# A change to a kernel

A Trainium2 kernel in raw Bass. Each change is traced through the code before it is run; then its result is given, and at the end why.

## The inputs

From the reference program:

~~~python
kernel_name = 'mk_seq_preln_d1_jaxref_r8_dc0886'
_drawn_inputs = setup_inputs
def setup_inputs(seed: int=0):
    np.random.seed(seed)
    _w = jnp.asarray
    def _L0_attn_setup():
        import jax, jax.numpy as jnp
        import numpy as np
        B, L, D = (2, 256, 128)
        H, HD = (16, 64)
        LD = 32
        key = jax.random.key(seed)
        ks = jax.random.split(key, 6)
        s = lambda fan_in: 1.0 / np.sqrt(fan_in)
        x_bld = jax.random.normal(ks[0], (B, L, D), dtype=jnp.float32)
        Wq = jax.random.normal(ks[1], (D, H, HD), dtype=jnp.float32) * s(D)
        Wkv_down = jax.random.normal(ks[2], (D, LD), dtype=jnp.float32) * s(D)
        Wk_up = jax.random.normal(ks[3], (LD, H, HD), dtype=jnp.float32) * s(LD)
        Wv_up = jax.random.normal(ks[4], (LD, H, HD), dtype=jnp.float32) * s(LD)
        Wout = jax.random.normal(ks[5], (H, HD, D), dtype=jnp.float32) * s(H * HD)
        return {'x_bld': x_bld, 'Wq': Wq, 'Wkv_down': Wkv_down, 'Wk_up': Wk_up, 'Wv_up': Wv_up, 'Wout': Wout}
    _L0_attn_in = _L0_attn_setup()
    def _L0_ffn_setup():
        import jax, jax.numpy as jnp
        import numpy as np
        TEMPERATURE = 0.5
        CAPACITY_FACTOR = 1.25
        TOP_K = 1
        key = jax.random.key(seed)
        ks = jax.random.split(key, 5)
        B, S, D, H, E = (4, 256, 128, 256, 8)
        s = 0.02
        return {'x': jax.random.normal(ks[0], (B, S, D), jnp.float32), 'gate_w': jax.random.normal(ks[1], (E, D), jnp.float32) * s, 'gate_b': jnp.zeros((E,), jnp.float32), 'rms_w': jnp.ones((E,), jnp.float32), 'w1': jax.random.normal(ks[2], (E, D, H), jnp.float32) * s, 'b1': jnp.zeros((E, H), jnp.float32), 'w2': jax.random.normal(ks[3], (E, H, D), jnp.float32) * s, 'b2': jnp.zeros((E, D), jnp.float32)}
    _L0_ffn_in = _L0_ffn_setup()
    _d = {'L0_attn_x_bld': _L0_attn_in['x_bld'], 'L0_attn_Wq': _L0_attn_in['Wq'], 'L0_attn_Wkv_down': _L0_attn_in['Wkv_down'], 'L0_attn_Wk_up': _L0_attn_in['Wk_up'], 'L0_attn_Wv_up': _L0_attn_in['Wv_up'], 'L0_attn_Wout': _L0_attn_in['Wout'], 'L0_ffn_gate_w': _L0_ffn_in['gate_w'], 'L0_ffn_gate_b': _L0_ffn_in['gate_b'], 'L0_ffn_rms_w': _L0_ffn_in['rms_w'], 'L0_ffn_w1': _L0_ffn_in['w1'], 'L0_ffn_b1': _L0_ffn_in['b1'], 'L0_ffn_w2': _L0_ffn_in['w2'], 'L0_ffn_b2': _L0_ffn_in['b2']}
    _x0 = _d['L0_attn_x_bld']
    _d['L0_attn_x_bld'] = jax.random.normal(jax.random.fold_in(jax.random.key(seed), 1), (32, 256, 128), dtype=_x0.dtype)
    del _x0
    return _d
def setup_inputs(seed=0):
    import zlib
    import numpy as np
    out = dict(_drawn_inputs(seed))
    spreads = {'L0_ffn_gate_b': (0.0, 0.1),
     'L0_ffn_rms_w': (1.0, 0.2),
     'L0_ffn_b1': (0.0, 0.1),
     'L0_ffn_b2': (0.0, 0.1)}
    factors = {}
    for name, (base, spread) in spreads.items():
        noise = np.random.default_rng([zlib.crc32(name.encode()), seed]).standard_normal(out[name].shape)
        drawn = base * np.exp(spread * noise) if base else spread * noise
        out[name] = jnp.asarray(drawn.astype(out[name].dtype))
    for name, factor in factors.items():
        out[name] = (out[name] * factor).astype(out[name].dtype)
    return out
~~~

## The kernel

This version passes the check below. Parts that the changes do not touch are left out, as marked.

~~~python
import concourse.bass as bass
from concourse import mybir
from contextlib import ExitStack
def preln_block(nc, x, Wq, Wkv, Wk_up, Wv_up, Wout, gate_w, gate_b, rms_w, w1, b1, w2, b2, out):
    F32, F32R, BF16 = mybir.dt.float32, mybir.dt.float32r, mybir.dt.bfloat16
    ALU, ACT, AX = mybir.AluOpType, mybir.ActivationFunctionType, mybir.AxisListType
    B, L, D = x.shape
    _, H, HD = Wq.shape
    C = Wkv.shape[1]
    E, _, FH = w1.shape
    P = 128
    G = P // C
    NG = H // G
    QT = L // P
    NT = B * QT
    NBUF = 3
    PR = 6
    HC = E * FH // P
# ... lines 19 to 24 stand in the diff
    PG = G * L + G * P
    assert QT == 2 and D == P and B % NBUF == 2
    x_tiles = x.rearrange("b (s p) d -> p (b s) d", p=P)
    out_tiles = out.rearrange("b (s p) d -> p (b s) d", p=P)
    keep = ExitStack()
    with keep:
        def sem(name):
            return keep.enter_context(nc.semaphore(name))
        def sb(name, shape, dt=F32, ctx=keep):
            return ctx.enter_context(nc.sbuf_tensor(name, shape, dt))
        X = sb("X", [P, NT, D])
        stats = sb("stats", [P, NT, 6])
        mv = sb("mv", [P, NT, 2])
        std = sb("std", [P, NT])
        rstd = sb("rstd", [P, NT])
# ... lines 40 to 46 stand in the diff
        with ExitStack() as a:
# ... lines 48 to 54 stand in the diff
            q_lo = sb("q_lo", [P, NG, L], F32R, a)
            nmax = sb("nmax", [P, H, QT], F32, a)
            m_hi = sb("m_hi", [H * QT, P], F32R, a)
            m_lo = sb("m_lo", [H * QT, P], F32R, a)
            O = sb("O", [P, NG, L], F32, a)
            On = sb("On", [P, NG, L], F32, a)
            rden = sb("rden", [P, L], F32, a)
            rdb = sb("rdb", [P, NG, L], F32, a)
            wq_sb = Pr[0][:, 0:H * HD]
            wk_sb = Pr[1][0:C, 0:H * HD]
            wv_sb = Pr[2][0:C, 0:H * HD]
            wo_sb = Pr[3][:, 0:H * HD].rearrange("p (g o) -> p g o", o=D)
            wqT = Pr[4][:, 0:H * HD].rearrange("p (g d) -> p g d", d=D)
            wkvT = Pr[5][:, 0:H * C].rearrange("p (v g c) -> p v g c", v=2, c=C)
            wlat = sb("wlat", [P, 3, C], F32, a)
            A = sb("A", [P, H, C], F32, a)
            Wvo = sb("Wvo", [P, NG, D], F32, a)
# ... lines 72 to 83 stand in the diff
            q_stacked = [sem(f"q_stacked{i}") for i in range(NBUF)]
# ... lines 85 to 91 stand in the diff
                for u in range(NBUF):
                    step(u, 0, u, 3)
                with eng.Fori(1, B // NBUF - 1) as r:
                    for u in range(NBUF):
                        step(r * NBUF + u, r, u, 3)
                for i in range(B - 2 - NBUF, B):
                    step(i, i // NBUF, i % NBUF, min(3, B - 1 - i))
            def later(b, k):
                return not isinstance(b, int) or b >= k
            def turn(r, u, k):
                return r + (u + k) // NBUF, (u + k) % NBUF
            with nc.Block() as block:
                @block.sync
                def _(sp):
# ... lines 106 to 108 left out
                    sp.dma_start(X[:, 0:16, :], x_tiles[:, 0:16, :]).then_inc(x_in[0], 16)
                    sp.dma_start(wo_sb, Wout.rearrange("(g a) k o -> (a k) g o", a=2)).then_inc(wo_in, 16)
                    for n in range(1, 4):
                        sp.dma_start(X[:, 16 * n:16 * n + 16, :], x_tiles[:, 16 * n:16 * n + 16, :]).then_inc(x_in[n], 16)
                    sp.dma_start(w1_raw[:, :, :], w1.rearrange("e d f -> d e f")).then_inc(ffn_in, 16)
                    sp.dma_start(w2_sb[:, :, :], w2.rearrange("e (a p) d -> p (e a) d", p=P)).then_inc(ffn_in, 16)
                    def stack_q(b, r, u):
                        sp.wait_ge(q_lo_done, 2 * b + 2)
                        for j in range(G):
                            for k, src in enumerate((q_hi, q_lo, q_hi)):
                                sp.dma_start(Qs[u][k * C:(k + 1) * C, j::G, :].bitcast(F32),
                                             src[j * C:(j + 1) * C, :, :].bitcast(F32)).then_inc(q_stacked[u], 16)
# ... lines 121 to 131 left out
                        if ahead:
                            stack_m(i + 1, *turn(r, u, 1))
                    batches(sp, step)
                    sp.wait_ge(ffn_in, 32)
                @block.gpsimd
                def _(pool):
# ... lines 138 to 147 stand in the diff
                    pool.affine_select(out=one_t[:, :, :], in_=one_t[:, :, :], compare_op=ALU.is_ge, fill=0.0, base=0,
                                       pattern=[[-W, NG], [1, C]], channel_multiplier=0).then_inc(masks_set, 1)
                    pool.wait_ge(masks_set, 1)
                    pool.affine_select(out=one_t[:, :, :], in_=one_t[:, :, :], compare_op=ALU.is_ge, fill=0.0, base=W - 1,
# ... lines 152 to 167 stand in the diff
                        if later(b, 1):
                            pool.wait_ge(out_ready, b)
                        pool.tensor_tensor(On[:, :, :], O[:, :, :], rdb[:, :, :], ALU.mult).then_inc(on_done, 1)
                    def step(i, r, u, ahead):
                        for t in range(NG):
# ... lines 173 to 178 stand in the diff
                def _(act):
                    act.dma_start(wlat[:, 0, :], Wkv).then_inc(lat_in, 16)
                    act.dma_start(wlat[:, 1, :], Wkv).then_inc(lat_in, 16)
                    act.dma_start(wlat[:, 2, :], Wkv).then_inc(lat_in, 16)
                    act.wait_ge(wT_ready, 1)
                    act.activation(wqT, SB_[:, 0:2, :].rearrange("p a (g d) -> p (a g) d", d=D), ACT.Copy).then_inc(wT_copied, 1)
                    act.activation(wkvT, SB_[:, 2, :].rearrange("p (v g c) -> p v g c", v=2, c=C), ACT.Copy).then_inc(wT_copied, 1)
                    act.wait_ge(Awvo_ready, 1)
                    for s in range(2):
                        act.activation(A[:, :, :].rearrange("p (g a) c -> p g a c", a=2)[:, :, s, :],
                                       SA[:, s, 0:H // 2 * C].rearrange("p (g c) -> p g c", c=C),
                                       ACT.Copy, scale=float(HD) ** -0.5)
                    for j in range(G):
# ... lines 192 to 200 stand in the diff
                    def high_latents(b, u):
                        act.wait_ge(lat_ready, b + 1)
                        act.activation(Ls[u][0:KS, :], banks[0][0:KS, 0:L], ACT.Copy)
                        act.activation(Ln[u][:, :, :].rearrange("p s c -> p (s c)"), banks[0][:, L:L + QT * C],
                                       ACT.Copy).then_inc(lat_hi_done, 1)
                    def high_queries(b, before):
                        if before is not None:
                            act.wait_ge(q_stacked[before[1]], 16 * 3 * G * (before[0] + 1))
# ... lines 209 to 212 left out
                    def copy_o(b, t):
                        act.wait_ge(o_ready, NG * b + t + 1)
                        if later(b, 1):
                            act.wait_ge(on_done, b)
                        act.activation(O[:, t, :], banks[int(t != 1)][:, 0:L], ACT.Copy).then_inc(o_copied, 1)
                    def exps(b, t, u):
                        act.wait_ge(scoresT_ready, NG * b + t + 1)
                        if t >= 2 and later(b, 1):
# ... lines 221 to 227 stand in the diff
                    copy_xT(1)
                    high_latents(1, 1)
                    high_queries(1, (0, 0))
                    def step(i, r, u, ahead):
                        if ahead >= 2:
                            copy_xT(i + 2)
                        exps(i, 0, u)
                        if ahead >= 2:
                            high_latents(i + 2, (u + 2) % NBUF)
# ... lines 237 to 242 left out
                        exps(i, 3, u)
                        copy_o(i, 2)
                        copy_o(i, 3)
                    batches(act, step)
                @block.vector
                def _(dve):
# ... lines 249 to 265 stand in the diff
                        for s in range(QT):
                            n = bass.ds(b * QT + s, 1)
                            ins = dve.tensor_scalar(xn[:, s, :], X[:, n, :].rearrange("p o d -> p (o d)"),
                                                    mv[:, n, 0:1].rearrange("p o d -> p (o d)"), rstd[:, n],
                                                    ALU.subtract, ALU.mult)
                        ins.then_inc(xn_ready, 1)
                    def low_latents(b, u):
                        dve.wait_ge(lat_hi_done, b + 1)
                        dve.tensor_tensor(Ls[u][2 * C:KS, :], banks[0][2 * C:KS, 0:L], Ls[u][2 * C:KS, :].bitcast(F32),
# ... lines 275 to 281 left out
                    def maxima(b, t):
                        dve.wait_ge(scores_ready, NG * b + t + 1)
                        if t == 0 and later(b, 1):
                            dve.wait_ge(mT_ready, b)
                        dve.tensor_reduce(nmax[:, G * t:G * t + G, 0], SA[:, 0, :].rearrange("p (j k) -> p j k", k=P),
                                          axis=AX.X, op=ALU.max, negate=True)
                        dve.tensor_reduce(nmax[:, G * t:G * t + G, 1], SA[:, 1:3, :].rearrange("p a (j k) -> p (a j) k", k=L),
                                          axis=AX.X, op=ALU.max, negate=True).then_inc(max_done, 1)
                    def split_max(b, r, u):
                        dve.wait_ge(mT_ready, b + 1)
                        if later(b, 1):
# ... lines 293 to 297 left out
                    def invert_sums(b):
                        dve.wait_ge(d_ready, b + 1)
                        if later(b, 1):
                            dve.wait_ge(rdb_done, b)
                        dve.reciprocal(rden[:, :], banks[0][:, 0:L]).then_inc(rden_done, 1)
                    def spread_sums(b):
                        dve.wait_ge(rden_done, b + 1)
                        if later(b, 1):
                            dve.wait_ge(on_done, b)
                        dve.sem_inc(shuffles_begun, 1)
                        for t in range(NG):
                            ins = dve.stream_shuffle(rdb[:, t, :], rden[:, :], [C // NG * t] * 32)
                        ins.then_inc(rdb_done, 1)
                    def residual(b):
# ... lines 312 to 317 stand in the diff
                    for b in range(2):
                        low_latents(b, b)
                        low_queries(b)
                    normalize(2)
                    for t in range(NG):
                        maxima(0, t)
                    split_max(0, 0, 0)
                    def step(i, r, u, ahead):
                        if later(i, 1):
                            invert_sums(i - 1)
                        for t in range(NG):
                            if ahead:
                                maxima(i + 1, t)
                            if t == 0 and later(i, 1):
                                spread_sums(i - 1)
                            if t == 0 and ahead >= 2:
                                low_latents(i + 2, (u + 2) % NBUF)
                            if t == 1 and ahead >= 2:
                                low_queries(i + 2)
                        if later(i, 1):
# ... lines 338 to 344 stand in the diff
                    spread_sums(B - 1)
                    residual(B - 1)
                @block.tensor
                def _(pe):
                    pe.wait_ge(consts, 1)
                    pe.wait_ge(wq_in, 16)
                    for g in range(H // 2):
                        pe.transpose(SB_[:, g // 4, g % 4 * D:g % 4 * D + D], wq_sb[:, g * P:g * P + P], ident[:, :])
                    pe.wait_ge(wk_in, 32)
                    for v, w in enumerate((wk_sb, wv_sb)):
                        for g in range(H // 2):
                            at = (v * H // 2 + g) * C
                            ins = pe.transpose(SB_[:, 2, at:at + C], w[:, g * P:g * P + P], ident[0:C, 0:C])
# ... lines 358 to 360 left out
                    for h in range(H):
                        g, s = h // 2, h % 2
                        rows = slice(HD * s, HD * s + HD)
                        pe.matmul(SA[:, s, g * C:g * C + C], wqT[rows, g, :], wkvT[rows, 0, g, :], start=True, stop=True)
                    for h in range(H):
                        g, s, t, j = h // 2, h % 2, h // G, h % G
                        rows = slice(HD * s, HD * s + HD)
                        ins = pe.matmul(banks[s][C * j:C * j + C, t * D:t * D + D], wkvT[rows, 1, g, :], wo_sb[rows, g, :],
# ... lines 369 to 379 left out
                    def latents(b):
                        pe.wait_ge(xT_copied, b + 1)
                        pe.matmul(banks[0][0:KS, 0:L], wlat[:, :, :].rearrange("p k c -> p (k c)"), xnT[:, :], start=True, stop=True)
                        for s in range(QT):
                            ins = pe.matmul(banks[0][:, L + s * C:L + s * C + C], xnT[:, s * P:s * P + P], wlat[:, 0, :],
                                            start=True, stop=True)
                        ins.then_inc(lat_ready, 1)
                    def queries(b, k):
                        for t in range(2 * k, 2 * k + 2):
                            ins = pe.matmul(banks[1 - k][:, t % 2 * L:t % 2 * L + L],
                                            A[:, G * t:G * t + G, :].rearrange("p h c -> p (h c)"), xnT[:, :], start=True, stop=True)
                        ins.then_inc(q_ready, 1)
                    def scores(b, t, u):
                        pe.matmul(SA[:, 0, :], ident_b[:, :], mask[:, :, :].rearrange("p j k -> p (j k)"), start=True, stop=False,
                                  skip_group_check=True)
                        for a_ in range(2):
                            pe.matmul(SA[:, 1 + a_, :].rearrange("p (j k) -> p j k", k=L)[:, :, P:L], ident_b[:, :],
                                      mask[:, 0:2, :], start=True, stop=False, skip_group_check=True)
                        for j in range(G):
                            h = G * t + j
                            pe.matmul(SA[:, 0, j * P:j * P + P], Qs[u][0:KS, h, 0:P], Ls[u][0:KS, 0:P],
                                      start=False, stop=True, skip_group_check=True)
                            ins = pe.matmul(SA[:, 1 + j // 2, j % 2 * L:j % 2 * L + L], Qs[u][0:KS, h, P:L], Ls[u][0:KS, :],
                                            start=False, stop=True, skip_group_check=True)
                        ins.then_inc(scores_ready, 1)
                    def scores_T(b, t, u):
                        K = KS + 2
                        for a_ in range(2):
                            h = G * t + 2 * a_
                            pe.matmul(SB_[:, a_, :], Ls[u][0:K, 0:P], Qs[u][0:K, h:h + 2, :].rearrange("p h q -> p (h q)"),
                                      start=True, stop=True)
                        pe.matmul(SB_[:, 2, :], Ls[u][0:K, P:L], Qs[u][0:K, G * t:G * t + G, P:L],
                                  start=True, stop=True).then_inc(scoresT_ready, 1)
                    def parts(u, t):
                        p = Pr[(4 * u + t) % PR]
                        for j in range(G):
                            yield 0, j, p[:, j * L:j * L + L], slice(0, L)
                        for j in range(G):
                            yield 1, j, p[:, G * L + j * P:G * L + j * P + P], slice(P, L)
                    def weigh(b, t, u, bank):
                        pe.wait_ge(masked, NG * b + t + 1)
                        for s, j, p, q in parts(u, t):
                            ins = pe.matmul(bank[C * j:C * j + C, q], Ln[u][:, s, :], p, start=(s == 0), stop=(s == 1),
                                            skip_group_check=True)
# ... lines 424 to 433 stand in the diff
                        for s in range(QT):
                            for t in range(NG):
                                ins = pe.matmul(bank[:, s * D:s * D + D], On[:, t, s * P:s * P + P], Wvo[:, t, :],
                                                start=(t == 0), stop=(t == NG - 1))
                        ins.then_inc(out_ready, 1)
                    def transpose_max():
# ... lines 440 to 449 left out
                    pe.wait_ge(q_stacked[0], 16 * 3 * G)
                    for t in range(NG):
# ... lines 452 to 454 left out
                    pe.wait_ge(max_done, NG)
                    pe.wait_ge(q_lo_done, 4)
                    transpose_max()
                    def step(i, r, u, ahead):
                        r1, u1 = turn(r, u, 1)
                        for t in range(NG):
                            if ahead:
                                if t == 0:
                                    pe.wait_ge(q_stacked[u1], 16 * 3 * G * (r1 + 1))
                                pe.wait_ge(max_done, NG * (i + 1) + t)
                                scores(i + 1, t, u1)
                            if t == 0:
                                if later(i, 1):
# ... lines 468 to 471 left out
                            if t > 0 or later(i, 1):
                                pe.wait_ge(exp_done, NG * i + t)
# ... lines 474 to 476 left out
                            if t == 1 and ahead >= 2:
                                if later(i, 1):
                                    pe.wait_ge(o_copied, NG * i)
# ... lines 480 to 484 left out
                            if t == 2:
                                if ahead >= 2:
                                    pe.wait_ge(q_lo_done, 2 * i + 5)
                                else:
                                    pe.wait_ge(o_copied, NG * i)
# ... lines 490 to 493 left out
                            if t == 3:
                                pe.wait_ge(o_copied, NG * i + 1)
                                weigh(i, 2, u, banks[1])
                                pe.wait_ge(o_copied, NG * i + 2)
                                if later(i, 1):
                                    project(i - 1, banks[0])
                        pe.wait_ge(o_copied, NG * i + 3)
                        if ahead:
                            pe.wait_ge(max_done, NG * (i + 2))
                            transpose_max()
                        if later(i, 1):
# ... lines 505 to 512 left out
        with ExitStack() as f:
# ... lines 514 to 518 left out
            gw = sb("gw", [E, D], F32, f)
# ... lines 520 to 522 left out
            b2_rows = sb("b2_rows", [E, D], F32, f)
            ones = sb("ones", [E, P], F32, f)
            gate_bc = sb("gate_bc", [P, 2, E], F32, f)
            b2_bc = sb("b2_bc", [P, D], F32, f)
            mv2 = [sb(f"mv2_{u}", [P, CT, 2], F32, f) for u in range(2)]
            var_eps = sb("var_eps", [P, CT], F32, f)
            rstd2 = [sb(f"rstd2_{u}", [P, CT], F32, f) for u in range(2)]
            half = sb("half", [P, CT], F32, f)
            euler = sb("euler", [P, CT * E], F32, f)
            xn2 = sb("xn2", [P, CT, D], F32, f)
# ... lines 533 to 535 left out
            lg = sb("lg", [P, CT, E], F32, f)
            lg2 = sb("lg2", [P, CT, E], F32, f)
            ms = sb("ms", [P, CT], F32, f)
            rms = sb("rms", [P, CT], F32, f)
            z = sb("z", [P, CT, E], F32, f)
            ez = sb("ez", [P, CT, E], F32, f)
            zmax = sb("zmax", [P, CT], F32, f)
            g = sb("g", [P, CT], F32, f)
            norm = [sb(f"norm{u}", [P, CT], F32, f) for u in range(2)]
            y = [sb(f"y{u}", [P, CT, D], F32, f) for u in range(2)]
            bank_xT, bank_lg = SB_[:, 0, :], SB_[:, 1, :]
            b1_in, b1_done, gw_in, b2_in, f_consts = sem("b1_in"), sem("b1_done"), sem("gw_in"), sem("b2_in"), sem("f_consts")
            gwT_ready, w1h_done, w_done, gwh_done, bc_ready, bc_done = [sem(n_) for n_ in
                ("gwT_ready", "w1h_done", "w_done", "gwh_done", "bc_ready", "bc_done")]
            st2 = sb("st2", [P, CT, 6], F32, f)
            st2_done, aggrs_begun = sem("st2_done"), sem("aggrs_begun")
            fv = sem("fv")
            var_done, rstd2_done, xn2_done, xT2_ready, xhi_done, xlo_done = [sem(n_) for n_ in
# ... lines 554 to 561 stand in the diff
                    step(c, 0, c, True)
                with eng.Fori(1, NC // 2 - 1) as r:
                    for u in range(2):
                        step(2 * r + u, r, u, True)
                for c in range(NC - 2, NC):
                    step(c, c // 2, c % 2, c + 1 < NC)
            def after(c, k):
                return not isinstance(c, int) or c >= k
            with nc.Block() as block:
                @block.sync
                def _(sp):
# ... lines 573 to 577 left out
                    def step(c, r, u, more):
                        sp.wait_ge(y_done, c + 1)
                        sp.dma_start(out_tiles[:, bass.ds(c * CT, CT), :], y[u][:, :, :]).then_inc(stored[u], 16)
# ... lines 581 to 584 left out
                def _(pool):
# ... lines 586 to 589 left out
                    def rsqrt_var(c, u):
                        pool.wait_ge(var_done, c + 1)
                        pool.tensor_tensor(rstd2[u][:, :], var_eps[:, :], half[:, :], ALU.pow).then_inc(rstd2_done, 1)
                    def gates(c):
                        pool.wait_ge(ms_done, c + 1)
                        pool.tensor_tensor(rms[:, :], ms[:, :], half[:, :], ALU.pow).then_inc(rms_done, 1)
                        pool.wait_ge(z_done, c + 1)
                        pool.tensor_tensor(ez[:, :, :].rearrange("p j e -> p (j e)"), euler[:, :],
                                           z[:, :, :].rearrange("p j e -> p (j e)"), ALU.pow).then_inc(ez_done, 1)
                    rsqrt_var(0, 0)
                    gates(0)
                    def step(c, r, u, more):
                        if more:
# ... lines 603 to 606 left out
                def _(act):
                    act.activation(w1_hi[:, :, :], w1_raw[:, :, :], ACT.Copy).then_inc(w1h_done, 1)
                    def high_x(c, u):
                        act.wait_ge(xT2_ready, c + 1)
                        act.activation(x_hi[u][:, :], bank_xT, ACT.Copy).then_inc(xhi_done, 1)
                    high_x(0, 0)
                    act.wait_ge(gwT_ready, 1)
                    act.activation(b1_col[:, :], SB_[:, 1, E * CT:E * CT + HC], ACT.Copy).then_inc(b1_done, 1)
# ... lines 615 to 621 stand in the diff
                                act.wait_ge(down_done, HC * c + k + 1 - NH)
                            act.activation(hid[k % NH][:, :], SA[:, k % RU, :], ACT.Gelu,
                                           bias=b1_col[:, k:k + 1]).then_inc(hid_done, 1)
                    chunks(act, step)
                @block.vector
                def _(dve):
                    steps = [0]
                    def normalize(c, u):
                        for k in range(CT):
                            n = bass.ds(c * CT + k, 1)
                            ins = dve.bn_stats(st2[:, k, :], X[:, n, :].rearrange("p o d -> p (o d)"))
# ... lines 633 to 635 left out
                        for k in range(CT):
                            ins = dve.bn_aggr(mv2[u][:, k, :], st2[:, k, :])
                        ins.then_inc(fv, 1)
                        dve.wait_ge(fv, 6 * c + 1)
                        dve.tensor_scalar(var_eps[:, :], mv2[u][:, :, 1], EPS, None, ALU.add).then_inc(var_done, 1)
# ... lines 641 to 643 left out
                        for k in range(CT):
                            n = bass.ds(c * CT + k, 1)
                            ins = dve.tensor_scalar(xn2[:, k, :], X[:, n, :].rearrange("p o d -> p (o d)"), mv2[u][:, k, 0:1],
# ... lines 647 to 651 left out
                    def gate_in(c):
                        dve.wait_ge(lg_ready, c + 1)
                        dve.tensor_tensor(lg[:, :, :], bank_lg[:, 0:CT * E].rearrange("p (j e) -> p j e", e=E),
                                          gate_bc[:, 0:1, :].to_broadcast([P, CT, E]), ALU.add).then_inc(fv, 1)
                        dve.wait_ge(fv, 6 * c + 2)
                        dve.tensor_tensor(lg2[:, :, :], lg[:, :, :], lg[:, :, :], ALU.mult).then_inc(fv, 1)
                        dve.wait_ge(fv, 6 * c + 3)
                        dve.tensor_reduce(g[:, :], lg2[:, :, :], axis=AX.X, op=ALU.add).then_inc(fv, 1)
                        dve.wait_ge(fv, 6 * c + 4)
                        dve.tensor_scalar(ms[:, :], g[:, :], 1.0 / E, 1.1920928955078125e-07, ALU.mult, ALU.add).then_inc(ms_done, 1)
                    def gate_out(c, u):
                        dve.wait_ge(rms_done, c + 1)
                        dve.tensor_tensor(lg2[:, :, :], lg[:, :, :], rms[:, :].unsqueeze(2).to_broadcast([P, CT, E]), ALU.mult).then_inc(fv, 1)
# ... lines 665 to 691 stand in the diff
                                                           X[:, n, :].rearrange("p o d -> p (o d)"), ALU.mult, ALU.add)
                        ins.then_inc(y_done, 1)
                    normalize(0, 0)
                    dve.wait_ge(w1h_done, 1)
                    dve.tensor_tensor(w1_lo[:, :, :], w1_raw[:, :, :], w1_hi[:, :, :].bitcast(F32), ALU.subtract)
                    dve.wait_ge(gwT_ready, 1)
                    dve.tensor_copy(gw_hi[:, :], SB_[:, 2, 0:E]).then_inc(gwh_done, 1)
                    dve.wait_ge(gwh_done, 1)
                    dve.tensor_tensor(gw_lo[:, :], SB_[:, 2, 0:E], gw_hi[:, :].bitcast(F32), ALU.subtract)
                    dve.tensor_copy(gate_bc[:, 0, :], SB_[:, 2, E:2 * E])
                    dve.tensor_scalar(gate_bc[:, 1, :], SB_[:, 2, 2 * E:3 * E], 2.0, None, ALU.mult)
                    dve.tensor_copy(b2_bc[:, :], SB_[:, 2, D:2 * D]).then_inc(w_done, 1)
                    low_x(0, 0)
                    dve.wait_ge(w_done, 1)
                    gate_in(0)
                    gate_out(0, 0)
                    def step(c, r, u, more):
                        if more:
# ... lines 710 to 718 stand in the diff
                    pe.wait_ge(gw_in, 48)
                    pe.wait_ge(b2_in, 16)
                    pe.wait_ge(f_consts, 1)
                    pe.wait_ge(b1_in, 16)
                    pe.transpose(SB_[:, 1, E * CT:E * CT + HC], b1_rows[:, :], ident[0:HC, 0:HC])
                    pe.transpose(SB_[:, 2, 0:E], gw[:, :], ident[0:E, 0:E])
                    pe.matmul(SB_[:, 2, E:3 * E], ones[0:1, :], rows[:, :, :].rearrange("o a e -> o (a e)"), start=True, stop=True)
                    pe.matmul(SB_[:, 2, D:2 * D], ones[:, :], b2_rows[:, :], start=True, stop=True).then_inc(gwT_ready, 1)
                    def transpose_x(c):
# ... lines 728 to 730 left out
                        for k in range(CT):
                            ins = pe.transpose(bank_xT[:, k * P:k * P + P], xn2[:, k, :], ident[:, :])
                        ins.then_inc(xT2_ready, 1)
                    def logits(c, u):
# ... lines 735 to 737 left out
                        for k in range(CT):
# ... lines 739 to 742 left out
                    def up(c, k, u):
                        if k >= RU or after(c, 1):
                            pe.wait_ge(hid_done, HC * c + k + 1 - RU)
# ... lines 746 to 748 left out
                        ins.then_inc(up_ready, 1)
                    def down(c, k, u):
                        pe.wait_ge(hid_done, HC * c + k + 1)
                        for j in range(CT):
                            ins = pe.matmul(banks[u][:, j * D:j * D + D], hid[k % NH][:, j * P:j * P + P], w2_sb[:, k, :],
                                            start=(k == 0 and j == 0), stop=(k == HC - 1), skip_group_check=True)
                        ins.then_inc(down_done, 1)
                    transpose_x(0)
                    pe.wait_ge(w_done, 1)
                    pe.wait_ge(b1_done, 1)
                    logits(0, 0)
                    def step(c, r, u, more):
                        up(c, 0, u)
                        if after(c, 2):
                            pe.wait_ge(y_done, c - 1)
# ... lines 764 to 772 stand in the diff
_INS = ["L0_attn_x_bld", "L0_attn_Wq", "L0_attn_Wkv_down", "L0_attn_Wk_up", "L0_attn_Wv_up", "L0_attn_Wout", "L0_ffn_gate_w",
        "L0_ffn_gate_b", "L0_ffn_rms_w", "L0_ffn_w1", "L0_ffn_b1", "L0_ffn_w2", "L0_ffn_b2"]
def kernel(**inputs):
    import numpy as _np
    import concourse.bacc as _bacc
    from concourse import mybir as _mybir
# ... lines 779 to 790 left out
~~~

## The check

Each version is built for the chip and then run in the instruction-level simulator with its race detector on. The run must end, and the outputs must be finite and agree with the reference within bounds. A version can fail by a data race, a semaphore race, a deadlock, NaN or inf, wrong values, a read of memory that it has not written, or a refusal by the build. The simulator fills memory that was never written with NaN and refuses most reads of bytes that still belong to an earlier tile.

## Change 1, to the kernel above

~~~diff
--- before.py
+++ after.py
@@ -19,6 +19,7 @@
     CH = 512
     CT = CH // P
     NC = NT // CT
+    SQ = NT // 4
     EPS = 1e-5
     MASKED = -1.0e30
     KS = 3 * C
@@ -40,7 +41,6 @@
         ident = sb("ident", [P, P])
         w1_raw = sb("w1_raw", [P, E, FH])
         w2_sb = sb("w2_sb", [P, HC, D])
-        eps_col = sb("eps_col", [P, 1])
         banks = [keep.enter_context(nc.psum_tensor(f"bank{i}", [P, 512], F32)) for i in range(2)]
         SA = keep.enter_context(nc.psum_tensor("scores_q", [P, 3, 512], F32))
         SB_ = keep.enter_context(nc.psum_tensor("scores_k", [P, 3, 512], F32))
@@ -48,7 +48,7 @@
             Qs = [sb(f"Qstack{i}", [P, H, L], F32R, a) for i in range(NBUF)]
             Ls = [sb(f"Lstack{i}", [P, L], F32R, a) for i in range(NBUF)]
             Ln = [sb(f"latent{i}", [P, QT, C], F32, a) for i in range(NBUF)]
-            Pr = [sb(f"probs{i}", [P, PG], F32, a) for i in range(PR)]
+            Pr = [sb(f"probs{i}", [P, PG + G * P], F32, a) for i in range(PR)]
             xn = sb("xn", [P, QT, D], F32, a)
             xnT = sb("xnT", [P, L], F32, a)
             q_hi = sb("q_hi", [P, NG, L], F32R, a)
@@ -72,12 +72,14 @@
             ident_b = sb("ident_b", [P, P], BF16, a)
             mask = sb("mask", [P, G, P], BF16, a)
             one_t = sb("one_t", [P, NG, C], F32, a)
+            neg_half = sb("neg_half", [P, SQ], F32, a)
             x_in = [sem(f"x_in{i}") for i in range(4)]
             wq_in, wk_in, wo_in, lat_in, ffn_in = sem("wq_in"), sem("wk_in"), sem("wo_in"), sem("lat_in"), sem("ffn_in")
             consts, zeroed = sem("consts"), sem("zeroed")
             masks_set, ones_set, selects_begun, shuffles_begun = sem("masks_set"), sem("ones_set"), sem("selects_begun"), sem("shuffles_begun")
             wT_ready, wT_copied, Awvo_ready, Awvo_copied = sem("wT_ready"), sem("wT_copied"), sem("Awvo_ready"), sem("Awvo_copied")
-            stats_step, std_done, rstd_done = sem("stats_step"), sem("std_done"), sem("rstd_done")
+            var_ready, rstd_done = sem("var_ready"), sem("rstd_done")
+            stats_done, aggr_done = sem("stats_done"), sem("aggr_done")
             xn_ready, xT_ready, xT_copied = sem("xn_ready"), sem("xT_ready"), sem("xT_copied")
             lat_ready, lat_hi_done, lat_lo_done = sem("lat_ready"), sem("lat_hi_done"), sem("lat_lo_done")
             q_ready, q_hi_done, q_lo_done = sem("q_ready"), sem("q_hi_done"), sem("q_lo_done")
@@ -85,7 +87,7 @@
             m_stacked = [sem(f"m_stacked{i}") for i in range(NBUF)]
             scores_ready, max_done = sem("scores_ready"), sem("max_done")
             mT_ready, mhi_done, m_done = sem("mT_ready"), sem("mhi_done"), sem("m_done")
-            scoresT_ready, exp_done, masked = sem("scoresT_ready"), sem("exp_done"), sem("masked")
+            scoresT_ready, exp_done, masked, summed = sem("scoresT_ready"), sem("exp_done"), sem("masked"), sem("summed")
             o_ready, o_copied, d_ready, rden_done, rdb_done = sem("o_ready"), sem("o_copied"), sem("d_ready"), sem("rden_done"), sem("rdb_done")
             on_done, out_ready, x1_done, stats2_done = sem("on_done"), sem("out_ready"), sem("x1_done"), sem("stats2_done")
             def batches(eng, step):
@@ -138,10 +140,14 @@
                     pool.memset(ident[:, :], 0.0).then_inc(zeroed, 1)
                     pool.memset(mask[:, :, :], 0.0).then_inc(zeroed, 1)
                     pool.memset(one_t[:, :, :], 1.0).then_inc(zeroed, 1)
-                    pool.memset(eps_col[:, :], EPS).then_inc(zeroed, 1)
+                    pool.memset(neg_half[:, :], -0.5).then_inc(zeroed, 1)
                     pool.wait_ge(zeroed, 4)
                     pool.affine_select(out=ident[:, :], in_=ident[:, :], compare_op=ALU.not_equal, fill=1.0, base=0,
                                        pattern=[[-1, P]], channel_multiplier=1).then_inc(consts, 1)
+                    def root(n):
+                        pool.wait_ge(var_ready, n + 1)
+                        pool.tensor_tensor(rstd[:, SQ * n:SQ * n + SQ], std[:, SQ * n:SQ * n + SQ], neg_half[:, :],
+                                           ALU.pow).then_inc(rstd_done, 1)
                     pool.affine_select(out=mask[:, :, :], in_=mask[:, :, :], compare_op=ALU.is_ge, fill=MASKED, base=0,
                                        pattern=[[0, G], [-1, P]], channel_multiplier=1).then_inc(consts, 1)
                     W = C // NG
@@ -152,16 +158,19 @@
                                        pattern=[[W, NG], [-1, C]], channel_multiplier=0).then_inc(consts, 1)
                     pool.wait_ge(consts, 3)
                     pool.tensor_copy(ident_b[:, :], ident[:, :]).then_inc(consts, 1)
+                    root(0)
                     def mask_probs(b, t, r, u):
                         g = (4 * u + t) % PR
                         pool.wait_ge(exp_done, NG * b + t + 1)
                         pool.sem_inc(selects_begun, 1)
-                        low = Pr[g][:, 0:G * L].rearrange("p (j q) -> p j q", q=L)[:, :, 0:P]
-                        high = Pr[g][:, G * L:PG].rearrange("p (j q) -> p j q", q=P)
+                        blocks = Pr[g][:, :].rearrange("p (n q) -> p n q", q=P)
+                        low, high, late = blocks[:, 0:2 * G:2, :], blocks[:, 2 * G:3 * G, :], blocks[:, 1:2 * G:2, :]
                         for part in (low, high):
                             ins = pool.affine_select(out=part, in_=part, compare_op=ALU.is_ge, fill=0.0, base=0,
                                                      pattern=[[0, G], [1, P]], channel_multiplier=-1)
                         ins.then_inc(masked, 1)
+                        pool.wait_ge(masked, NG * b + t + 1)
+                        pool.tensor_tensor(blocks[:, 3 * G:4 * G, :], late, high, ALU.add).then_inc(summed, 1)
                     def divide(b):
                         pool.wait_ge(o_copied, NG * b + NG)
                         pool.wait_ge(rdb_done, b + 1)
@@ -173,6 +182,8 @@
                             mask_probs(i, t, r, u)
                             if t == 1 and later(i, 1):
                                 divide(i - 1)
+                        if isinstance(i, int) and i + 1 < 4:
+                            root(i + 1)
                     batches(pool, step)
                     divide(B - 1)
                 @block.scalar
@@ -192,9 +203,6 @@
                         ins = act.activation(Wvo[C * j:C * j + C, :, :],
                                              (banks[j % 2])[C * j:C * j + C, :].rearrange("p (t o) -> p t o", o=D), ACT.Copy)
                     ins.then_inc(Awvo_copied, 1)
-                    act.wait_ge(stats_step, 1)
-                    act.wait_ge(zeroed, 4)
-                    act.activation(std[:, :], mv[:, :, 1], ACT.Sqrt, bias=eps_col[:, 0:1]).then_inc(std_done, 1)
                     def copy_xT(b):
                         act.wait_ge(xT_ready, b + 1)
                         act.activation(xnT[:, :], banks[0][:, 0:L], ACT.Copy).then_inc(xT_copied, 1)
@@ -221,7 +229,7 @@
                             act.wait_ge(d_ready, b)
                         if t < 2 and later(b, 2):
                             act.wait_ge(d_ready, b - 1)
-                        act.activation(Pr[(NG * u + t) % PR][:, :], SB_[:, :, :].rearrange("p a q -> p (a q)"), ACT.Exp).then_inc(exp_done, 1)
+                        act.activation(Pr[(NG * u + t) % PR][:, 0:PG], SB_[:, :, :].rearrange("p a q -> p (a q)"), ACT.Exp).then_inc(exp_done, 1)
                     copy_xT(0)
                     high_latents(0, 0)
                     high_queries(0, None)
@@ -249,17 +257,18 @@
                     for u in range(NBUF):
                         ins = dve.memset(Ls[u][KS:P, :].bitcast(F32), 1.0)
                     ins.then_inc(ones_set, 1)
-                    for n in range(NT):
-                        if n % 16 == 0:
-                            dve.wait_ge(x_in[n // 16], 16)
-                        ins = dve.bn_stats(stats[:, n, :], X[:, n, :])
-                    ins.then_inc(stats2_done, 1)
-                    dve.wait_ge(stats2_done, 1)
-                    for n in range(NT):
-                        ins = dve.bn_aggr(mv[:, n, :], stats[:, n, :])
-                    ins.then_inc(stats_step, 1)
-                    dve.wait_ge(std_done, 1)
-                    dve.reciprocal(rstd[:, :], std[:, :]).then_inc(rstd_done, 1)
+                    def token_stats(n):
+                        dve.wait_ge(x_in[n], 16)
+                        for k in range(SQ * n, SQ * n + SQ):
+                            ins = dve.bn_stats(stats[:, k, :], X[:, k, :])
+                        ins.then_inc(stats_done, 1)
+                        dve.wait_ge(stats_done, n + 1)
+                        for k in range(SQ * n, SQ * n + SQ):
+                            ins = dve.bn_aggr(mv[:, k, :], stats[:, k, :])
+                        ins.then_inc(aggr_done, 1)
+                        dve.wait_ge(aggr_done, n + 1)
+                        dve.tensor_scalar(std[:, SQ * n:SQ * n + SQ], mv[:, SQ * n:SQ * n + SQ, 1], EPS, None,
+                                          ALU.add).then_inc(var_ready, 1)
                     def normalize(b):
                         if later(b, 1):
                             dve.wait_ge(xT_ready, b)
@@ -312,6 +321,7 @@
                         dve.wait_ge(out_ready, b + 1)
                         xb = X[:, bass.ds(b * QT, QT), :]
                         dve.tensor_tensor(xb, banks[0][:, 0:L].rearrange("p (s d) -> p s d", d=D), xb, ALU.add).then_inc(x1_done, 1)
+                    token_stats(0)
                     dve.wait_ge(rstd_done, 1)
                     normalize(0)
                     normalize(1)
@@ -338,7 +348,11 @@
                             residual(i - 1)
                         if ahead:
                             split_max(i + 1, *turn(r, u, 1))
+                        if isinstance(i, int) and i + 1 < 4:
+                            token_stats(i + 1)
                         if ahead >= 3:
+                            if later(i, NBUF):
+                                dve.wait_ge(rstd_done, 4)
                             normalize(i + 3)
                     batches(dve, step)
                     invert_sums(B - 1)
@@ -424,10 +438,12 @@
                         ins.then_inc(o_ready, 1)
                     def sums(b, u, bank):
                         for t in range(NG):
-                            pe.wait_ge(masked, NG * b + t + 1)
-                            for s, j, p, q in parts(u, t):
-                                ins = pe.matmul(bank[C * j:C * j + C, q], one_t[:, t, :], p, start=(s == 0 and t == 0),
-                                                stop=(s == 1 and t == NG - 1), skip_group_check=True)
+                            pe.wait_ge(summed, NG * b + t + 1)
+                            blocks = Pr[(NG * u + t) % PR][:, :].rearrange("p (n q) -> p n q", q=P)
+                            for j in range(G):
+                                last = 3 * G + j
+                                ins = pe.matmul(bank[C * j:C * j + C, 0:L], one_t[:, t, :], blocks[:, 2 * j:last + 1:last - 2 * j, :],
+                                                start=(t == 0), stop=(t == NG - 1), skip_group_check=True)
                         ins.then_inc(d_ready, 1)
                     def project(b, bank):
                         pe.wait_ge(on_done, b + 1)
@@ -554,8 +570,8 @@
                 ("var_done", "rstd2_done", "xn2_done", "xT2_ready", "xhi_done", "xlo_done")]
             lg_ready, ms_done, rms_done, z_done, ez_done, norm_done = [sem(n_) for n_ in
                 ("lg_ready", "ms_done", "rms_done", "z_done", "ez_done", "norm_done")]
-            up_ready, hid_done, down_done, yb_done, y_done = [sem(n_) for n_ in
-                ("up_ready", "hid_done", "down_done", "yb_done", "y_done")]
+            up_ready, hid_done, down_done, gate_step, bias_added, y_done = [sem(n_) for n_ in
+                ("up_ready", "hid_done", "down_done", "gate_step", "bias_added", "y_done")]
             stored = [sem(f"stored{u}") for u in range(2)]
             def chunks(eng, step):
                 for c in range(2):
@@ -615,7 +631,7 @@
                     act.wait_ge(b1_done, 1)
                     def step(c, r, u, more):
                         for k in range(HC):
-                            if more and k == 8:
+                            if more and k == 5:
                                 high_x(c + 1, 1 - u)
                             act.wait_ge(up_ready, HC * c + k + 1)
                             if k >= NH or after(c, 1):
@@ -665,27 +681,27 @@
                         dve.wait_ge(fv, 6 * c + 5)
                         dve.tensor_tensor(lg[:, :, :], lg2[:, :, :], gate_bc[:, 1:2, :].to_broadcast([P, CT, E]), ALU.mult).then_inc(fv, 1)
                         dve.wait_ge(fv, 6 * c + 6)
-                        dve.tensor_reduce(zmax[:, :], lg[:, :, :], axis=AX.X, op=ALU.max).then_inc(yb_done, 1)
-                        dve.wait_ge(yb_done, 8 * c + 1)
+                        dve.tensor_reduce(zmax[:, :], lg[:, :, :], axis=AX.X, op=ALU.max).then_inc(gate_step, 1)
+                        dve.wait_ge(gate_step, 5 * c + 1)
                         dve.tensor_tensor(z[:, :, :], lg[:, :, :], zmax[:, :].unsqueeze(2).to_broadcast([P, CT, E]), ALU.subtract).then_inc(z_done, 1)
                         dve.wait_ge(ez_done, c + 1)
-                        dve.tensor_reduce(ms[:, :], ez[:, :, :], axis=AX.X, op=ALU.add).then_inc(yb_done, 1)
-                        dve.wait_ge(yb_done, 8 * c + 2)
-                        dve.reciprocal(g[:, :], ms[:, :]).then_inc(yb_done, 1)
-                        dve.wait_ge(yb_done, 8 * c + 3)
-                        dve.tensor_scalar(zmax[:, :], g[:, :], 1e-06, None, ALU.add).then_inc(yb_done, 1)
-                        dve.wait_ge(yb_done, 8 * c + 4)
-                        dve.reciprocal(ms[:, :], zmax[:, :]).then_inc(yb_done, 1)
-                        dve.wait_ge(yb_done, 8 * c + 5)
+                        dve.tensor_reduce(ms[:, :], ez[:, :, :], axis=AX.X, op=ALU.add).then_inc(gate_step, 1)
+                        dve.wait_ge(gate_step, 5 * c + 2)
+                        dve.reciprocal(g[:, :], ms[:, :]).then_inc(gate_step, 1)
+                        dve.wait_ge(gate_step, 5 * c + 3)
+                        dve.tensor_scalar(zmax[:, :], g[:, :], 1e-06, None, ALU.add).then_inc(gate_step, 1)
+                        dve.wait_ge(gate_step, 5 * c + 4)
+                        dve.reciprocal(ms[:, :], zmax[:, :]).then_inc(gate_step, 1)
+                        dve.wait_ge(gate_step, 5 * c + 5)
                         dve.tensor_tensor(norm[u][:, :], g[:, :], ms[:, :], ALU.mult).then_inc(norm_done, 1)
                     def finish(c, r, u):
                         dve.wait_ge(down_done, HC * c + HC)
                         if after(c, 2):
                             dve.wait_ge(stored[u], 16 * r)
                         dve.tensor_tensor(y[u][:, :, :], banks[u][:, :].rearrange("p (j d) -> p j d", d=D),
-                                          b2_bc[:, :].unsqueeze(1).to_broadcast([P, CT, D]), ALU.add).then_inc(yb_done, 3)
+                                          b2_bc[:, :].unsqueeze(1).to_broadcast([P, CT, D]), ALU.add).then_inc(bias_added, 1)
                         dve.wait_ge(norm_done, c + 1)
-                        dve.wait_ge(yb_done, 8 * c + 8)
+                        dve.wait_ge(bias_added, c + 1)
                         for k in range(CT):
                             n = bass.ds(c * CT + k, 1)
                             ins = dve.scalar_tensor_tensor(y[u][:, k, :], y[u][:, k, :], norm[u][:, k:k + 1],
@@ -710,9 +726,8 @@
                             normalize(c + 1, 1 - u)
                             low_x(c + 1, 1 - u)
                             gate_in(c + 1)
+                            gate_out(c + 1, 1 - u)
                         finish(c, r, u)
-                        if more:
-                            gate_out(c + 1, 1 - u)
                     chunks(dve, step)
                 @block.tensor
                 def _(pe):
@@ -764,9 +779,9 @@
                         for k in range(1, HC):
                             up(c, k, u)
                             down(c, k - 1, u)
-                            if more and k == 6:
+                            if more and k == 4:
                                 transpose_x(c + 1)
-                            if more and k == 11:
+                            if more and k == 7:
                                 logits(c + 1, 1 - u)
                         down(c, HC - 1, u)
                     chunks(pe, step)
~~~

### Trace

1. The hunks in order, with B=32, L=256, D=P=128, H=16, C=32, G=NG=4, QT=2, NT=64, PG=1536, HC=16, CT=4, NC=16.
- `SQ = NT // 4` is 16.
- `eps_col` goes.
- Each `Pr[i]` grows from 1536 to 2048 columns.
- `neg_half` [P,16] is new. `var_ready`, `stats_done`, `aggr_done` and `summed` arrive; `stats_step` and `std_done` go.
- Pool gets `root(n)` (pow into `rstd`) and an add into `Pr` blocks 12..15.
- ACT loses its Sqrt and two waits; Exp writes `0:PG`.
- DVE gets `token_stats(n)` per quarter, and a wait on `rstd_done` 4.
- PE `sums` uses one matmul per (t,j).
- FFN: `yb_done` splits into `gate_step` and `bias_added`; `gate_out` moves before `finish`; `high_x` moves to k=5, `transpose_x` to 4, `logits` to 7.

2. Space. `keep` holds 32768+1536+512+256+256+512+8192+8192 = 52224 B. The attention scope holds Qs 49152, Ls 3072, Ln 768, Pr 49152, xn and xnT 2048, q_hi and q_lo 8192, nmax 128, m_hi and m_lo 1024, O and On 8192, rden 1024, rdb 4096, wlat 384, A and Wvo 4096, ident_b 256, mask 1024, one_t 512, neg_half 64: 133184 B. The sum is 185408 B, about 181 KiB, against roughly 208 KiB usable by the Trainium skill's SBUF page. It fits, with more than 5 KiB to spare.

3. Is `neg_half` written before `root(0)` reads it? It replaces the fourth memset, and `pool.wait_ge(zeroed, 4)` still counts four increments. `root` waits `var_ready` n+1, then reads `std[:, 16n:16n+16]`, written by the DVE op that makes that increment. All three operands are [P,16] fp32 in SBUF, and `rstd2` already uses pow on this engine. (var+eps)^-0.5 equals the old 1/sqrt.

4. `token_stats(n)`. It waits `x_in[n]` 16, runs bn_stats on tiles 16n..16n+15, and waits `stats_done` n+1 before bn_aggr, then `aggr_done` n+1 before reading `mv`. Each same-engine read-after-write has its semaphore, which the VectorE page of the Trainium skill requires. The waits are static numbers. n=0 runs in the prologue; steps 0, 1, 2 run n=1, 2, 3; in the Fori `i` is no int, and for 27..31 `i + 1 < 4` fails. All four quarters run exactly once.

5. Does any `normalize` run ahead of its quarter? Quarter 0 holds batches 0..7. The prologue normalizes 0, 1, 2 after `rstd_done` 1; steps 0, 1, 2 normalize 3, 4, 5, still quarter 0. Step 3 (r=1,u=0) normalizes 6 after `rstd_done` 4, since `later` is true for a register value; batch 8 comes at step 5. Step 28 normalizes 31 behind the same wait. `residual(i-1)` touches tiles 0..3 by step 2, while `token_stats(3)` reads 48..63.

6. Can `root(1)` and DVE lock each other? Pool step 0 ends at `root(1)`, needing `var_ready` 2. DVE issues it after `split_max(1)`, which needs `mT_ready` 2; the PE waits `o_copied` 3 first, hence `weigh(0,2)` and `masked` 3, all earlier in Pool step 0. In step 1, `residual(0)` needs `on_done` 1 from `divide(0)`, issued at t=1 before `root(2)`; `split_max(2)` needs `masked` 7, also before it. Step 2 has the same shape with `masked` 11. DVE step 3 waits for `root(3)`, which follows only step-2 masks and `divide(1)`. No cycle.

7. Removed waits. ACT lost `stats_step` and `zeroed` 4, needed only for `mv` and `eps_col`, which it no longer reads. DVE lost `std_done`, which also put `xn_ready` after ACT's Wvo copies out of `banks`. Can PE now transpose xn into `banks[0]` too early? ACT still increments `Awvo_copied` on its last copy, but its waiter lies in left-out lines. No printed line shows PE without that wait, so this stays a residual risk rather than a finding.

8. Mask blocks. With n of 128 columns, `low` is blocks 0,2,4,6, the old columns j·256..+127; `high` is 8..11; `late` is 1,3,5,7. The add reads `late`, covered by `exp_done` 4b+t+1, and `high`, covered by the wait on `masked` 4b+t+1. Output 12..15 overlaps neither input nor the weight aliases in columns 0..1023. ACT's Exp output is 1536 wide, equal to its input.

9. `sums` slices. For j=0: 0:13:12 gives blocks 0,12. j=1: 2:14:11 gives 2,13. j=2: 4:15:10 gives 4,14. j=3: 6:16:9 gives 6,15. Each is [P,2,128], 256 columns into `bank[32j:32j+32, 0:256]`. Block 2j is the masked key tile 0 for queries 0..127; block 12+j is both key tiles for 128..255. The denominators match the old sum.

10. Start bits. At t=0 each j starts once over 0:L in its own quadrant; t=1..3 accumulate on the same columns. Four j's occupy four quadrants, so no start clears another's bits.

11. Reuse of `Pr`. Slot (4b+t)%6 was last used six tiles before. For t≥2 that is (b-1,t-2), gated by `d_ready` b; for t<2 it is (b-2,t+2), gated by `d_ready` b-1. Since `sums` waits `summed`, `d_ready` also implies the Pool adds are over. A later add waits `exp_done`, which follows that gate, so blocks 12..15 are not overwritten under the PE. `summed` has one producer in order; `divide(b)` depends only on sums whose adds stand earlier in the queue.

12. FFN counts. `gate_step` rises five times per chunk, with waits 5c+1..5c+5; chunk 0 ends at 5 and chunk 1 starts with 6. `bias_added` rises once, wait c+1. `fv` keeps its six increments in the same order.

13. `gate_out(c+1)` before `finish(c)`: it writes `norm[1-u]`, while `finish(c)` reads `norm[u]`. `norm[1-u]` was last read by `finish(c-1)`, earlier on DVE. `norm_done` may be c+2 when `finish(c)` waits c+1, harmlessly. Pool `gates(c+1)` needs only `ms_done` and `z_done`, both issued before `finish(c)`. `z`, `ms`, `g`, `zmax` are not read by `finish`.

14. Moved k. ACT at k=5 waits `xT2_ready` c+2; PE issues it after `up(4)` and `down(3)`, needing hidden chunks 0..3 only. PE then runs `down(4)` needing hidden chunk 4, done before ACT's `high_x`. At k=7 `logits(c+1)` follows `down(6)`, so ACT is past k=5 and `high_x`; DVE's `low_x` precedes its wait for `down_done` in `finish(c)`. `transpose_x` needs `normalize(c+1)`, which follows `finish(c-1)` and so `down_done` 16c, already issued. PE's own gate is `y_done` c-1, from `finish(c-2)`. For the last chunk `more` is false everywhere.

15. Weighing: no printed line gives a fault. The riskiest new access is Pool's add into blocks 12..15, closed by `pool.wait_ge(masked, NG * b + t + 1)` and by PE's wait on `summed`. The removed `std_done` ordering, step 7, is the remaining doubt. The forecast is that the version passes.

Verdict before the run: it passes the check (chance of passing: 88 in 100).

### Result

The version passed the check.

## Why change 1 passed

A near version deadlocked:

~~~text
DeadlockException: Deadlock detected!
simulate(): machine quiescent with 45 timeline(s) still parked — deadlock:
  core 0 I-105: parked on SemWait { wait: SyncWait { sync_type: semaphore, id: 142, ant_name: Some("m_done"), wait_mode: sem_ge_imm, wait_value: Some(2), wait_reg: None }, receive_overhead_ns: 0 }
  core 0 I-1201: parked on SemWait { wait: SyncWait { sync_type: semaphore, id: 140, ant_name: Some("mT_ready"), wait_mode: sem_ge_imm, wait_value: Some(2), wait_reg: None }, receive_overhead_ns: 11 }
[cut]
~~~

From that version to this one:

~~~diff
--- before.py
+++ after.py
@@ -180,9 +180,9 @@
                     def step(i, r, u, ahead):
                         for t in range(NG):
-                            if t == 2 and isinstance(i, int) and i + 1 < 4:
-                                root(i + 1)
                             mask_probs(i, t, r, u)
                             if t == 1 and later(i, 1):
                                 divide(i - 1)
+                        if isinstance(i, int) and i + 1 < 4:
+                            root(i + 1)
                     batches(pool, step)
                     divide(B - 1)
@@ -351,6 +351,7 @@
                         if isinstance(i, int) and i + 1 < 4:
                             token_stats(i + 1)
-                            dve.wait_ge(rstd_done, i + 2)
                         if ahead >= 3:
+                            if later(i, NBUF):
+                                dve.wait_ge(rstd_done, 4)
                             normalize(i + 3)
                     batches(dve, step)
~~~

The likeliest place to break is Pool's blocking `pool.wait_ge(var_ready, n + 1)`, because the masks stand on the same in-order queue. This version runs `root(i + 1)` after the `for t in range(NG)` loop, so all four masks of the step are issued first.

The near version ran `root(i + 1)` at t == 2, before `mask_probs(0, 2, ...)`. In step 0 that gives a cycle:
- Pool waits for `var_ready` 2.
- DVE raises it in `token_stats(1)`, which stands after `split_max(1, ...)`, and that waits for `mT_ready` 2.
- PE reaches the transpose that feeds it only after `pe.wait_ge(o_copied, NG * i + 3)`.
- The third copy needs `weigh(0, 2, ...)`, hence `masked` 3.
- `masked` 3 is the mask held behind `root(1)`.

The message prints the wait on `mT_ready` 2, which is likely DVE's `split_max`, and a wait on `m_done` 2, likely SP's stacking behind it. Pool's own wait is in the cut part.

The rule comes from the code: a wait placed on a queue must not precede work that its producer needs.

On a chip. No chip run of this version is shown, and a pass in the simulator leaves that open.

The trace in hindsight. The forecast was right. Step 6 decided it: it follows `var_ready` 2 through `mT_ready` 2 and `o_copied` 3 to `masked` 3, and finds that mask earlier in Pool's step; `masked` 7 and 11 recount correctly for steps 1 and 2. The 185408 B, the block pairs of step 9 and the slot reuse of step 11 recount as stated.

Step 15 ranks Pool's add as the riskiest access, while the near run shows the place of `root` to be the tight one. Step 7 stays open on left-out PE lines; the clean run settles it for the simulator. Steps 13 and 14 rest partly on left-out Pool and PE lines.

To carry over. When a change puts a blocking wait on an engine's queue beside per-tile work, trace the producer of that semaphore back through every engine, and check that nothing it needs stands behind the wait on the same queue.
